# A change to a kernel

A Trainium2 kernel in raw Bass for eight cores. Each change is traced through the code before it is run; then its result is given, and at the end why.

## The inputs

From the reference program:

~~~python
kernel_name = 'mk_recurrent_d1_jaxref_1024_4e6351'
~~~

The reference program's inputs, by name, type and shape, before any split over the cores:

~~~text
L0_attn_x: float32 [2, 8192, 1024]
L0_attn_Wq: float32 [1024, 1024]
L0_attn_bq: float32 [1024]
L0_attn_Wk: float32 [1024, 1024]
L0_attn_bk: float32 [1024]
L0_attn_Wv: float32 [1024, 1024]
L0_attn_bv: float32 [1024]
L0_attn_Wo: float32 [1024, 1024]
L0_attn_bo: float32 [1024]
L0_ffn_W_fc: float32 [4096, 1024]
L0_ffn_ln_w: float32 [4096]
L0_ffn_ln_b: float32 [4096]
L0_ffn_W_proj: float32 [1024, 4096]
~~~

## The kernel

This version passes the check below. Parts that the changes do not touch are left out, as marked.

~~~python
import numpy as np
from contextlib import ExitStack
import ml_dtypes
import concourse.bass as bass
import concourse.mybir as mybir
F32 = mybir.dt.float32
BF16 = mybir.dt.bfloat16
AF = mybir.ActivationFunctionType
ALU = mybir.AluOpType
AXX = mybir.AxisListType.X
D = 1024
HP = 8
FF = 4096
HCN = FF // 128
SEQ = 8192
NG = SEQ // 512
OWN = SEQ // 4
LN_EPS = 1e-5
ABS_EPS = 1e-6
def build():
# ... lines 21 to 36 left out
    tabk = inp("tabk", [NG, 128, 4096], BF16)
# ... lines 38 to 47 left out
    def sb(name, shape, dt=F32):
        return es.enter_context(nc.sbuf_tensor(name, shape, dt))
    S = nc.alloc_semaphore
    identb = sb("identb", [128, 128], BF16)
    ones_f = sb("ones_f", [128, 128])
    epscol = sb("epscol", [128, 1])
    ones_b = sb("ones_b", [128, 128], BF16)
# ... lines 55 to 68 left out
    pb = [es.enter_context(nc.psum_tensor(f"pb{i}", [128, 512], F32)) for i in range(4)]
    esA = ExitStack()
    sbA = lambda name, shape, dt=F32: esA.enter_context(nc.sbuf_tensor(name, shape, dt))
    ind_s = sbA("ind_s", [128, 1024], BF16)
    sq = [sbA(f"sq{i}", [128, 1024], BF16) for i in range(2)]
    kr = [sbA(f"kr{i}", [128, 1024], BF16) for i in range(2)]
    kab = [sbA(f"kab{i}", [128, 1024], BF16) for i in range(2)]
    Vst = [sbA(f"Vst{i}", [128, 8 * 4 * 192], BF16) for i in range(2)]
    Wv_sb = sbA("Wv_sb", [128, 8 * D], BF16)
    xnT = [sbA(f"xnT{i}", [128, 8 * 512], BF16) for i in range(2)]
    Wq_sb = sbA("Wq_sb", [128, 8 * D], BF16)
    xo = [sbA(f"xo{i}", [128, 8 * 512], BF16) for i in range(2)]
    xt = sbA("xt", [128, 4 * D])
    Wk_sb = sbA("Wk_sb", [128, 8 * D], BF16)
    gt = [sbA(f"gt{i}", [128, D]) for i in range(2)]
    xnb = [sbA(f"xnb{i}", [128, D], BF16) for i in range(2)]
    gjunk = sbA("gjunk", [128, D], BF16)
# ... lines 86 to 91 stand in the diff
    rst = [sbA(f"rst{i}", [128, 4]) for i in range(2)]
    esA.close()
    esW = ExitStack()
    acc1 = esW.enter_context(nc.sbuf_tensor("acc1", [128, D], F32))
    acc0 = esW.enter_context(nc.sbuf_tensor("acc0", [128, D], F32))
    zb = [esW.enter_context(nc.sbuf_tensor(f"zb{i}", [128, D], F32)) for i in range(3)]
    wo_sb = esW.enter_context(nc.sbuf_tensor("wo_sb", [128, 8 * D], BF16))
    esB = ExitStack()
# ... lines 100 to 111 left out
    cx = [sbB(f"cx{i}", [128, 512]) for i in range(2)]
    ey = [sbB(f"ey{i}", [128, 512]) for i in range(2)]
    esB.close()
    esD = ExitStack()
    sbD = lambda name, shape, dt=F32: esD.enter_context(nc.sbuf_tensor(name, shape, dt))
    wpp = sbD("wpp", [128, HCN * D], BF16)
    hT = [sbD(f"hT{i}", [128, HCN * 256], BF16) for i in range(2)]
    t1 = [sbD(f"t1{i}", [128, 512]) for i in range(2)]
# ... lines 120 to 126 stand in the diff
    negmu = sbD("negmu", [128, 16])
    varc = sbD("varc", [128, 16])
    rstdc = sbD("rstdc", [128, 16])
    bob = sbD("bob", [128, D])
    esD.close()
    esW.close()
    s_const = S("const_by_gpsimd")
    q_const = S("q_const")
    q_c0 = S("q_const_of_projections")
# ... lines 136 to 146 left out
    s_xo = S("own_xnT_kept")
    q_xn = S("q_xn")
    q_tab = [S("q_tab0"), S("q_tab1")]
    s_k = S("qk_projected")
    s_kev = S("qk_copied")
    s_m = S("rope_products")
    s_rope = S("rotated")
    s_sq = S("squared")
# ... lines 155 to 161 stand in the diff
    q_g = [S("q_g0"), S("q_g1")]
    s_gabs = S("gabs_summed")
    s_gd = S("gamma_dve")
    s_gp = S("gamma_pe")
    s_bd = S("bound_dve")
    s_bp = S("bound_pe")
    s_ba = S("bound_act")
    q_kv = [S(f"q_kv{i}") for i in range(4)]
# ... lines 170 to 174 left out
    s_ue = S("unit_copied")
# ... lines 176 to 193 left out
    s_hqa = S("h2_summed")
    s_hr = S("h_sums_folded")
# ... lines 196 to 198 left out
    s_sd = S("h_stats_dve")
# ... lines 200 to 207 left out
    KU = lambda g, p: 4 * g + 4 * (g // 4) + p
# ... lines 209 to 212 left out
    G0 = [0]
    for q, s in UNITS:
        G0.append(G0[-1] + NST[s])
    NSTEP = G0[-1]
# ... lines 217 to 221 left out
    STEPS = [(u, q, s, parts) for u, (q, s) in enumerate(UNITS) for parts in parts_of(s)]
# ... lines 223 to 228 left out
    for G in range(NSTEP):
        u, k = STEPS[G][0], G - G0[STEPS[G][0]]
        at = G + 2 if u == 0 else max(G + 2, G0[u] + 4 + k // 2)
        AV1[at].append(G)
        AV2[at + 1].append(G)
    NB = 4 * HCN
# ... lines 235 to 237 left out
    for G in range(NSTEP):
        k, n = G - G0[STEPS[G][0]], FILL[-1]
        if G < hold or k < 2 or 4 <= k < 7 or len(STEPS[G][3]) == 2:
            more = 0
        elif k < 4:
            more = 2 * k - 2
        else:
            more = 2 if n % 16 < 8 or n % 8 in (0, 3, 6) else 1
        more = min(more, 8 - n % 8, 8 * (NB + 1) - n)
        FILL.append(n + more)
        if more and (n + more) % 8 == 0:
# ... lines 249 to 255 left out
    for u in range(31):
        at = max(at, G0[u + 1] + 2)
# ... lines 258 to 262 left out
    for G in range(NSTEP):
# ... lines 264 to 267 left out
        if not todo:
# ... lines 269 to 271 left out
            elif np_ < HCN and np_ < nf:
# ... lines 273 to 277 left out
        PREP[G] = todo.pop(0)
        if not todo:
            ends.append(G)
    assert len(ORDER) == 64 and not todo
    TILE_AT = [ORDER.index(j) for j in range(64)]
    FREE_AT = {G0[4 * q + 3] + min(16 * r + 15, NST[3] - 1): (q + 1, r) for q in range(7) for r in range(4)}
    tr_ps = [psS[0][:, 0:512].bitcast(BF16), psS[0][:, 512:1024].bitcast(BF16)]
# ... lines 285 to 294 stand in the diff
        e.wait_ge(s_ind, NU)
        e.wait_ge(s_vev, 8 * NG)
        e.wait_ge(s_xo, NG)
        e.wait_ge(s_gabs, 64)
# ... lines 299 to 306 stand in the diff
    def attn_over(e):
        e.wait_ge(s_pv, NSTEP)
        e.wait_ge(s_nr, 12 * 32)
    def ffn1_over(e):
        e.wait_ge(s_f, 4 * HCN)
        e.wait_ge(s_zc, 4 * HCN)
        for i in range(4):
# ... lines 314 to 318 left out
    def sync_program(e):
# ... lines 320 to 324 left out
        def load_tab(t):
            s, r = divmod(t, 5)
            if t >= 2:
                e.wait_ge(s_rope, 4 * (t - 1))
            src = tabq[s] if r == 4 else tabk[4 * s + r]
            e.dma_start(out=tab[t % 2][:], in_=src).then_inc(q_tab[t % 2], 16)
        def store_k(g, p):
# ... lines 332 to 338 stand in the diff
                        in_=Vst[g % 2][:].rearrange("p (q c v) -> p q c v", q=8, c=4)).then_inc(q_vo[g % 2], 16)
        for sub in range(4):
            load_x(0, sub)
        e.dma_start(out=bkc[:], in_=bk_c).then_inc(q_c0, 16)
        e.dma_start(out=bqc[:], in_=bq_c).then_inc(q_c0, 16)
        load_tab(0)
        e.dma_start(out=ind_s[:], in_=ind_i).then_inc(q_c0, 16)
        for sub in range(4):
            load_x(1, sub)
        load_tab(1)
        for g in range(NG):
            t = g + g // 4
            store_k(g, 0)
            if g + 2 < NG:
# ... lines 353 to 355 left out
            if g + 2 < NG:
# ... lines 357 to 362 left out
            if g == NG - 1:
# ... lines 364 to 377 left out
                        in_=K_dram[q, :, 2048 * r:2048 * (r + 1)]).then_inc(q_kv[r], 16)
            e.dma_start(out=Vsb[:, 16 * 192 * r:16 * 192 * (r + 1)],
                        in_=V_dram[q, :, 16 * 192 * r:16 * 192 * (r + 1)]).then_inc(q_kv[r], 16)
        e.wait_ge(s_xn, 4 * NG)
        e.wait_ge(s_tr, 4 * NG)
        e.wait_ge(s_k, KU(NG - 1, 3) + 1)
        e.wait_ge(s_gabs, 64)
# ... lines 385 to 392 stand in the diff
        for tt in range(4):
            e.dma_start(out=xn5[:, 4096 * tt:4096 * (tt + 1)], in_=xn_dram[tt]).then_inc(q_xt, 16)
        for G in range(NSTEP):
            for n in BLOCKS_AT.get(G, []):
                hc, tt = divmod(n, 4)
                e.wait_ge(s_zc, n + 1)
                e.dma_start(out=z_dram[hc, :, tt * 512:(tt + 1) * 512], in_=zst[n % 4][:]).then_inc(q_z[n % 4], 16)
# ... lines 400 to 422 left out
    def gpsimd_program(e):
# ... lines 424 to 435 left out
        e.memset(ones_f[:], 1.0)
        e.memset(ones_b[:], 1.0)
# ... lines 438 to 445 left out
        for g in range(NG):
            s, k = divmod(g, 4)
# ... lines 448 to 451 left out
            e.tensor_copy(out=xo[s % 2][:].rearrange("p (f t) -> p f t", f=8)[:, :, 128 * k:128 * (k + 1)],
                          in_=xnT[g % 2][:].rearrange("p (f t) -> p f t", f=8)[:, :, 0:128]).then_inc(s_xo, 1)
# ... lines 454 to 481 left out
        def load_z(k):
            b, i = divmod(k, 8)
# ... lines 484 to 492 left out
    def tensor_program(e):
        e.wait_ge(s_const, 2)
        def transpose_x(g, sub):
# ... lines 496 to 499 left out
            for fc in range(8):
                tr = e.transpose(tr_ps[w % 2][:, fc * 128:(fc + 1) * 128], xnb[w % 2][:, fc * 128:(fc + 1) * 128],
                                 identb[:])
            tr.then_inc(s_tr, 1)
        def project_k(g, p):
            u = KU(g, p)
            if p == 0:
                e.wait_ge(s_xev, 4 * (g + 1))
            if g == 0:
                e.wait_ge(q_wk[p], 16)
            if u:
                e.wait_ge(s_kev, 2 * (u - 1) if p == 0 and g % 4 == 0 else 2 * u)
            for ab, bank in ((0, kA), (1, kB)):
                for fc in range(8):
                    c = fc * D + 256 * p + 128 * ab
                    mm = e.matmul(bank, Wk_sb[:, c:c + 128], xnT[g % 2][:, fc * 512:(fc + 1) * 512],
                                  start=(fc == 0), stop=(fc == 7))
            mm.then_inc(s_k, 1)
        def project_q(s, p):
            u = QU(s, p)
            banks = (kA, kB) if p % 2 == 0 else (v0[:], v1[:])
            if p == 0:
                e.wait_ge(s_xo, 4 * (s + 1))
                e.wait_ge(q_wq, 16)
                e.wait_ge(s_kev, 2 * u)
            elif p == 1:
                e.wait_ge(s_vev, 8 * (4 * s + 4) if s < 3 else 8 * (NG - 1))
            else:
                e.wait_ge(s_kev, 2 * (u - 1))
            for ab in range(2):
                for fc in range(8):
                    c = fc * D + 256 * p + 128 * ab
                    mm = e.matmul(banks[ab], Wq_sb[:, c:c + 128], xo[s % 2][:, fc * 512:(fc + 1) * 512],
                                  start=(fc == 0), stop=(fc == 7))
            mm.then_inc(s_k, 1)
        def project_v(g, sub):
# ... lines 536 to 550 stand in the diff
        def norms(u, p, bank):
            e.wait_ge(s_sq, u + 1)
            e.matmul(bank[:], ind_s[:, 128 * p:128 * (p + 1)], sq[u % 2][:, 0:512], start=(p == 0), stop=False)
            e.matmul(bank[:], ind_s[:, 512 + 128 * p:512 + 128 * (p + 1)], sq[u % 2][:, 512:1024],
# ... lines 555 to 568 stand in the diff
            if p == 1:
# ... lines 570 to 577 stand in the diff
        for g in range(2, NG - 1):
            project_k(g, 0)
            if g % 4 == 0:
                norms(QU(g // 4 - 1, 2), 2, qu)
# ... lines 582 to 598 stand in the diff
                s = g // 4
                project_q(s, 0)
                norms(KU(g, 3), 3, ku)
                project_q(s, 1)
                project_q(s, 2)
                if s:
                    e.wait_ge(s_uq, 2 * s)
                norms(QU(s, 0), 0, qu)
# ... lines 607 to 620 stand in the diff
        project_q(3, 3)
        norms(QU(3, 1), 1, qu)
        project_v(g, 0)
        norms(QU(3, 2), 2, qu)
        project_v(g, 1)
        norms(QU(3, 3), 3, qu)
        project_v(g, 2)
        e.wait_ge(s_bd, 2)
        e.matmul(pb[2][:, 0:16], ones_f[0:16, :], udiag[:], start=True, stop=True).then_inc(s_bp, 1)
        e.wait_ge(s_gd, 1)
        e.matmul(pb[3][:, 0:2], ones_f[:], gs2[:], start=True, stop=True).then_inc(s_gp, 1)
        project_v(g, 3)
        e.wait_ge(s_xev, 4 * NG)
        e.wait_ge(s_kev, 2 * NU)
        def scores(G):
# ... lines 636 to 641 stand in the diff
            qc = q * OWN + s * 512
            for kc, a, o in parts:
                w = 512 - 128 * a
                e.matmul(b[:, o:o + w], Ksb[0:64, 128 * kc:128 * (kc + 1)], Q_sb[0:64, qc + 128 * a:qc + 512],
                         start=True, stop=True)
                mm = e.matmul(b[:, 512 + o:512 + o + w], Ksb[64:128, 128 * kc:128 * (kc + 1)],
                              Q_sb[64:128, qc + 128 * a:qc + 512], start=True, stop=True, tile_position=(64, 0))
            mm.then_inc(s_S, 1)
        def weigh(H, kind, second):
            u, q, s, parts = STEPS[H]
            if not second:
                if H == 0:
                    e.wait_ge(s_vev, 8 * NG)
# ... lines 655 to 658 left out
                if H == G0[u] and u:
                    e.wait_ge(s_ue, u)
            P = Pb[H % 5]
            first = H == G0[u] and not second
            for n, (kc, a, o) in enumerate(parts):
                last = H == G0[u + 1] - 1 and second and n == len(parts) - 1
# ... lines 665 to 668 left out
                if kind == 0:
                    e.matmul(oA, wA[0:64], pA[0:64], start=first, stop=last)
                    mm = e.matmul(oB, wB[64:128], pB[64:128], start=first, stop=last, tile_position=(64, 0))
                else:
                    e.matmul(oB, wB[0:64], pB[0:64], start=first, stop=last)
                    mm = e.matmul(oA, wA[64:128], pA[64:128], start=first, stop=last, tile_position=(64, 0))
            mm.then_inc(s_pv if second else s_r1, 1)
        def ffn_low(n, fc):
            hc, tt = divmod(n, 4)
            if fc == 0:
# ... lines 679 to 687 left out
            mm = e.matmul(fps[n % 2][:], wfc[hc % 3][0:64, fc * 128:(fc + 1) * 128],
                          xn5[0:64, tt * 4096 + fc * 512:tt * 4096 + (fc + 1) * 512], start=(fc == 0), stop=False)
            if fc == 7:
                mm.then_inc(s_fl, 1)
        def ffn_high(n, fc):
            hc, tt = divmod(n, 4)
            if fc == 0:
                e.wait_ge(s_fl, n + 1)
            mm = e.matmul(fps[n % 2][:], wfc[hc % 3][64:128, fc * 128:(fc + 1) * 128],
                          xn5[64:128, tt * 4096 + fc * 512:tt * 4096 + (fc + 1) * 512], start=False, stop=(fc == 7),
                          tile_position=(64, 0))
            if fc == 7:
                mm.then_inc(s_f, 1)
        def ffn_slot(k):
            m, fc = divmod(k, 8)
            if m < NB:
                ffn_low(m, fc)
            if m:
                ffn_high(m - 1, fc)
        def c_row(i):
# ... lines 708 to 713 left out
            e.matmul(fps[i % 2][:], ones_f[:], a[:, 512 * (i % 2):512 * (i % 2) + 512],
                     start=True, stop=True).then_inc(s_cp, 1)
        for G in range(NSTEP + 4):
# ... lines 717 to 720 left out
            elif AV1[G] + AV2[G] and AV2[G - 1]:
# ... lines 722 to 732 left out
        def out_proj(k):
            tc, half = divmod(k, 2)
            if k == 0:
                e.wait_ge(q_wo, 16)
            if k % 8 == 0:
                e.wait_ge(s_nr, 12 * (28 + tc // 4 + 1))
            if k >= 2:
                e.wait_ge(s_o, 4 * (k - 2) + 2)
            for cc in range(8):
                mm = e.matmul(wop[half], Q_sb[:, cc * OWN + tc * 128:cc * OWN + (tc + 1) * 128],
                              wo_sb[:, cc * D + half * 512:cc * D + (half + 1) * 512],
                              start=(cc == 0), stop=(cc == 7))
            mm.then_inc(s_wo, 1)
        def ffn_out(k, groups):
            tc, half = divmod(k, 2)
            b = tc // 2
            if groups[0] == 0:
                if k == 0:
                    e.wait_ge(q_w2, 16 * 8)
                if k < 2:
                    e.wait_ge(s_cc, k + 3)
                if k >= 4:
                    e.wait_ge(s_t, 2 * (k - 4) + 1)
            for i in groups:
                if k % 4 == 0:
                    e.wait_ge(s_gelu, 8 * b + i + 1)
                for hc in range(4 * i, 4 * i + 4):
                    c = hc * 256 + (tc % 2) * 128
                    mm = e.matmul(ops[k % 4], hT[b % 2][:, c:c + 128],
                                  wpp[:, hc * D + half * 512:hc * D + (half + 1) * 512],
                                  start=(hc == 0), stop=(hc == HCN - 1))
# ... lines 764 to 790 stand in the diff
        for i in range(8):
            for k in range(4):
                ffn_out(k, [i])
            for k in ([0], [1], [2, 3], [4, 5], [6, 7], [], [], [])[i]:
                sum_squares(k)
            if i == 6:
                stats(0)
                sum_squares(8)
# ... lines 799 to 819 stand in the diff
            e.wait_ge(s_mv, 4 * (g + 1))
            if g:
                e.wait_ge(s_rst, g)
            if g >= 2:
                e.wait_ge(s_xn, 4 * (g - 1))
            e.activation(out=lnv[:], in_=mv[g % 2][:].rearrange("p (s k) -> p s k", k=2)[:, :, 1], func=AF.Ln,
                         bias=epscol[:]).then_inc(s_lnv, 1)
            e.wait_ge(s_lnv, g + 1)
            e.activation(out=rst[g % 2][:], in_=lnv[:], func=AF.Exp, scale=-0.5).then_inc(s_rst, 1)
        def copy_x(g, sub):
            w = 4 * g + sub
            e.wait_ge(s_tr, w + 1)
            if sub == 0 and g >= 2:
                e.wait_ge(s_xo, g - 1)
            e.copy(out=xnT[g % 2][:].rearrange("p (f t) -> p f t", f=8)[:, :, sub * 128:(sub + 1) * 128],
                   in_=tr_ps[w % 2].rearrange("p (f t) -> p f t", f=8)).then_inc(s_xev, 1)
        def copy_qk(u, p, banks, bias):
            e.wait_ge(s_k, u + 1)
            if u >= 2:
                e.wait_ge(s_m, u - 1)
            for ab in range(2):
                e.activation(out=kab[u % 2][:, 512 * ab:512 * (ab + 1)], in_=banks[ab], func=AF.Identity,
                             bias=bias[:, 2 * p + ab:2 * p + ab + 1]).then_inc(s_kev, 1)
        def copy_v(g, sub):
            v = 4 * g + sub
# ... lines 845 to 854 stand in the diff
                e.wait_ge(s_gabs, j)
            e.activation(out=gjunk[:], in_=gt[j % 2][:], func=AF.Abs, accum_out=gsum[:, j:j + 1]).then_inc(s_gabs, 1)
        rstd(0)
        for sub in range(4):
            copy_x(0, sub)
        e.wait_ge(q_c0, 16 * 3)
        e.wait_ge(s_const, 3)
        copy_qk(KU(0, 0), 0, (kA, kB), bkc)
        rstd(1)
        for p in range(1, 4):
            copy_qk(KU(0, p), p, (kA, kB), bkc)
        for sub in range(4):
# ... lines 867 to 876 stand in the diff
        for g in range(2, NG - 1):
            js = list(GABS[g])
            copy_qk(KU(g, 0), 0, (kA, kB), bkc)
            rstd(g + 1)
# ... lines 881 to 896 stand in the diff
            if g % 4 == 3:
                for p in range(4):
                    copy_qk(QU(g // 4, p), p, (kA, kB) if p % 2 == 0 else (v0[:], v1[:]), bqc)
        g = NG - 1
        for p in range(4):
            copy_qk(KU(g, p), p, (kA, kB), bkc)
        for p in range(4):
            copy_qk(QU(3, p), p, (kA, kB) if p % 2 == 0 else (v0[:], v1[:]), bqc)
        for sub in range(3):
            copy_v(g, sub)
# ... lines 907 to 910 left out
        copy_v(NG - 1, 3)
        e.wait_ge(s_tr, 4 * NG)
# ... lines 913 to 915 left out
        for G in range(NSTEP):
# ... lines 917 to 922 left out
        def gelu(k):
            b, i = divmod(k, 8)
            h = hT[b % 2][:, 1024 * i:1024 * (i + 1)]
            e.wait_ge(q_zb[k % 3], 16 * (k // 3 + 1))
            if i == 0 and b >= 2:
                e.wait_ge(s_pj, 4 * (b - 1))
                e.wait_ge(s_ha, 8 * (b - 1))
            e.activation(out=h, in_=zb[k % 3][:], func=AF.Gelu).then_inc(s_gelu, 1)
            if k == 0:
                e.wait_ge(s_pv, NSTEP)
            if k >= 2:
                e.wait_ge(s_hqa, k - 1)
            e.wait_ge(s_gelu, k + 1)
            e.activation(out=hsq[k % 2][:], in_=h, func=AF.Square).then_inc(s_hsq, 1)
        def rstd_h(b):
            e.wait_ge(s_sd, 4 * (b + 1))
            e.activation(out=varc[:, 2 * b:2 * b + 2], in_=varc[:, 2 * b:2 * b + 2], func=AF.Ln,
                         bias=epscol[:]).then_inc(s_sa, 1)
            e.wait_ge(s_sa, 2 * b + 1)
            e.activation(out=rstdc[:, 2 * b:2 * b + 2], in_=varc[:, 2 * b:2 * b + 2], func=AF.Exp,
                         scale=-0.5).then_inc(s_sa, 1)
        def gate(k):
            tc, half = divmod(k, 2)
            e.wait_ge(s_t, 2 * k + 2)
            if half == 0 and tc >= 2:
                e.wait_ge(q_y[tc % 2], 16 * (tc // 2))
            e.activation(out=out[tc % 2][:, 512 * half:512 * (half + 1)], in_=t1[k % 2][:], func=AF.Tanh,
                         scale=0.5).then_inc(s_si, 1)
        for k in range(8):
            gelu(k)
        e.wait_ge(s_nr, 12 * 32)
# ... lines 954 to 962 stand in the diff
                gelu(8 * b + 13)
            gate(4 * b + 1)
            if more:
                gelu(8 * b + 14)
                gelu(8 * b + 15)
            gate(4 * b + 2)
            gate(4 * b + 3)
    def vector_program(e):
        e.wait_ge(s_const, 2)
        def stats(g):
            for sub in range(4):
                w = 4 * g + sub
                e.wait_ge(q_x[sub], 16 * (g + 1))
                if w >= 4:
                    e.wait_ge(s_mv, w - 3)
                for hf in range(2):
                    e.bn_stats(out=bst[:, 12 * sub + 6 * hf:12 * sub + 6 * hf + 6],
                               in_=xt[:, sub * D + 512 * hf:sub * D + 512 * (hf + 1)]).then_inc(s_bst, 1)
            for sub in range(4):
                w = 4 * g + sub
                e.wait_ge(s_bst, 2 * w + 2)
                if sub == 0 and g >= 2:
                    e.wait_ge(s_rst, g - 1)
                e.bn_aggr(out=mv[g % 2][:, 2 * sub:2 * sub + 2],
                          in_=bst[:, 12 * sub:12 * sub + 12]).then_inc(s_mv, 1)
# ... lines 988 to 994 left out
        def rotate(u, p, t, dst):
            k = kab[u % 2]
            tp = tab[t % 2][:, 1024 * p:1024 * (p + 1)]
            if p == 0:
                e.wait_ge(q_tab[t % 2], 16 * (t // 2 + 1))
            e.wait_ge(s_kev, 2 * u + 2)
            if u:
                e.wait_ge(s_rope, u)
            e.tensor_mul(pa[:].rearrange("p (k t) -> p k t", k=2),
                         k[:, 0:512].rearrange("p (k t) -> p k t", k=1).broadcast_to([128, 2, 512]),
                         tp.rearrange("p (k t) -> p k t", k=2))
            e.tensor_mul(pbb[:, 0:512], k[:, 512:1024], tp[:, 512:1024])
            e.tensor_mul(pbb[:, 512:1024], k[:, 512:1024], tp[:, 0:512]).then_inc(s_m, 1)
            e.wait_ge(s_m, u + 1)
            e.tensor_sub(dst, pa[:].rearrange("p (k t) -> p k t", k=2),
                         pbb[:].rearrange("p (k t) -> p k t", k=2)).then_inc(s_rope, 1)
            e.wait_ge(s_rope, u + 1)
            if u >= 2:
                e.wait_ge(s_ind, u - 1)
# ... lines 1014 to 1022 stand in the diff
        def max_k(g):
            e.wait_ge(s_ind, KU(g, 3) + 1)
            e.reduce_max(uacc[:, 2:3], ku[0:16, :], axis=AXX).then_inc(s_uk, 1)
            e.wait_ge(s_uk, 2 * g + 1)
            e.tensor_max(uacc[:, 0:1], uacc[:, 0:1], uacc[:, 2:3]).then_inc(s_uk, 1)
        def max_q(s):
            e.wait_ge(s_ind, QU(s, 3) + 1)
# ... lines 1030 to 1032 left out
        stats(0)
        for sub in range(4):
            normalise(0, sub)
        stats(1)
# ... lines 1037 to 1044 left out
        stats(2)
# ... lines 1046 to 1054 left out
        for g in range(2, NG):
            more = g + 1 < NG
            if more:
                stats(g + 1)
# ... lines 1059 to 1063 left out
            if more:
# ... lines 1065 to 1067 left out
            if more:
# ... lines 1069 to 1079 left out
        e.wait_ge(s_uk, 2 * NG)
# ... lines 1081 to 1087 left out
        e.reduce_max(bias8[:], pb[2][:, 0:16].rearrange("p (q h) -> p q h", h=2), axis=AXX).then_inc(s_bd, 1)
        e.wait_ge(s_gp, 1)
        e.tensor_scalar(out=thr[:, 0:2], in0=pb[3][:, 0:2], scalar1=0.5 / (D * FF), scalar2=0.5 * ABS_EPS,
# ... lines 1091 to 1096 left out
        def ternary(n, i):
# ... lines 1098 to 1106 left out
            elif i == 1:
                e.tensor_scalar(out=tb[:], in0=wfb[b][:], scalar1=thr[:, 2 + w:3 + w], scalar2=None,
                                op0=ALU.is_lt).then_inc(s_tn, 1)
            elif i == 2 and w == 0:
# ... lines 1111 to 1114 left out
            elif i == 2:
                e.wait_ge(s_tn, c + 2)
                e.tensor_sub(ta[:], ta[:], tb[:]).then_inc(s_tn, 1)
            elif i == 3:
# ... lines 1119 to 1124 left out
            elif i == 4:
# ... lines 1126 to 1131 left out
        def unit_copy(u):
            e.wait_ge(s_pv, G0[u + 1])
# ... lines 1134 to 1136 left out
            e.tensor_copy(out=ey[u % 2][:], in_=cB[:]).then_inc(s_ue, 1)
        def unit_end(u, i):
            q, s = UNITS[u]
            x, y, r = cx[u % 2], ey[u % 2], rs[u % 2]
            k, step = divmod(i - 2, 3)
            c = slice(128 * k, 128 * (k + 1))
            qc = q * OWN + s * 512 + 128 * k
            if i == 0:
                e.wait_ge(s_ue, u + 1)
                e.tensor_copy(out=r[0:64, :], in_=x[64:128, :])
                e.tensor_copy(out=r[64:128, :], in_=y[0:64, :]).then_inc(s_sh, 1)
            elif i == 1:
                e.wait_ge(s_sh, 2 * u + 1)
                e.tensor_copy(out=x[64:128, :], in_=y[64:128, :]).then_inc(s_sh, 1)
            elif step == 0:
                e.wait_ge(s_sh, 2 * u + 2)
                e.reciprocal(out=r[:, c], in_=r[:, c]).then_inc(s_nr, 1)
            elif step == 1:
# ... lines 1155 to 1159 left out
        def ffn_copy(n):
            e.wait_ge(s_f, n + 1)
            if n >= 4:
                e.wait_ge(q_z[n % 4], 16 * (n // 4))
            e.tensor_copy(out=zst[n % 4][:], in_=fps[n % 2][:]).then_inc(s_zc, 1)
        def c_copy(i):
            a = (acc1, acc0)[i // 2]
            e.wait_ge(s_cp, i + 1)
# ... lines 1168 to 1174 stand in the diff
            if u and G == G0[u] + 1:
                unit_copy(u - 1)
            if DIAG[G]:
                kc, a, o = parts[-1]
                i, np2 = parts[0][0] % 4, len(parts)
                e.wait_ge(s_ex, G + 1)
                P = Pb[G % 5][:].rearrange("p (h t) -> p h t", h=2)
                if np2 == 1:
                    P = P[:, :, 0:128]
                    m = masks[:, 128 * i:128 * (i + 1)].rearrange("p (h t) -> p h t", h=1).broadcast_to([128, 2, 128])
                elif a == 3:
# ... lines 1186 to 1203 left out
        def add_h(k):
            b, i = divmod(k, 8)
            h = hT[b % 2][:, 1024 * i:1024 * (i + 1)]
            e.wait_ge(s_gelu, k + 1)
            if i == 0:
                if b:
                    e.wait_ge(s_hr, 2 * b)
                e.tensor_copy(out=hs[:], in_=h).then_inc(s_ha, 1)
            else:
                e.wait_ge(s_ha, k)
                e.tensor_add(hs[:], hs[:], h).then_inc(s_ha, 1)
        def fold(b):
            e.wait_ge(s_ha, 8 * (b + 1))
            if b:
# ... lines 1218 to 1233 stand in the diff
            c = slice(512 * half, 512 * (half + 1))
            t = t1[k % 2]
            e.wait_ge(s_pj, k + 1)
            if k % 4 == 0:
                e.wait_ge(s_sa, 2 * (tc // 2 + 1))
            if k >= 2:
                e.wait_ge(s_o, 4 * (k - 1))
            e.scalar_tensor_tensor(out=t[:], in0=acc1[:, c], scalar=negmu[:, tc:tc + 1], in1=ops[k % 4],
                                   op0=ALU.mult, op1=ALU.add).then_inc(s_t, 1)
            e.wait_ge(s_t, 2 * k + 1)
            e.scalar_tensor_tensor(out=t[:], in0=t[:], scalar=rstdc[:, tc:tc + 1], in1=acc0[:, c],
                                   op0=ALU.mult, op1=ALU.add).then_inc(s_t, 1)
        def gate_out(k):
            tc, half = divmod(k, 2)
            c = slice(512 * half, 512 * (half + 1))
            o, t = out[tc % 2], t1[k % 2]
            e.wait_ge(s_si, k + 1)
            e.scalar_tensor_tensor(out=o[:, c], in0=o[:, c], scalar=1.0, in1=t[:],
                                   op0=ALU.add, op1=ALU.mult).then_inc(s_o, 1)
            e.wait_ge(s_wo, k + 1)
            e.wait_ge(s_o, 4 * k + 1)
            e.tensor_add(t[:], wop[half], bob[:, c]).then_inc(s_o, 1)
            e.wait_ge(s_o, 4 * k + 2)
            e.tensor_mul(o[:, c], o[:, c], t[:]).then_inc(s_o, 1)
            if half == 0:
                e.wait_ge(q_f[tc % 2], 16 * (tc // 2 + 1))
            e.wait_ge(s_o, 4 * k + 3)
            e.scalar_tensor_tensor(out=o[:, c], in0=o[:, c], scalar=0.5, in1=xf[tc % 2][:, c],
                                   op0=ALU.mult, op1=ALU.add).then_inc(s_o, 1)
        for k in range(8):
            add_h(k)
        fold(0)
# ... lines 1266 to 1288 stand in the diff
        block.sync(sync_program)
        block.tensor(tensor_program)
        block.scalar(scalar_program)
        block.vector(vector_program)
        block.gpsimd(gpsimd_program)
    es.close()
    return nc
BF = ml_dtypes.bfloat16
def kv_rows(m):
    rows = []
    for g in range(NG):
# ... lines 1300 to 1302 left out
def own_rows(m):
    return np.concatenate([np.arange((4 * g + m) * 128, (4 * g + m + 1) * 128) for g in range(NG)])
# ... lines 1305 to 1307 left out
def rope_tables(pos):
    i = np.arange(D // 2, dtype=np.float32)
    fc = np.power(np.float32(10000.0), -2.0 * i / np.float32(D)).astype(np.float32)
    n = len(pos) // 512
    ang = pos.astype(np.float32)[None, :] * fc[:, None]
    cs = np.stack([np.cos(ang), np.sin(ang)], axis=0).reshape(2, 4, 128, n, 512)
    return np.ascontiguousarray(cs.transpose(3, 2, 1, 0, 4)).reshape(n, 128, 4096).astype(BF)
def prep_core(inp, c):
    b, m = divmod(c, 4)
# ... lines 1317 to 1353 left out
def kernel(**inputs):
# ... lines 1355 to 1357 left out
    res = run_bass_kernel_spmd(nc, in_maps, core_ids=list(range(8)))
    out = np.zeros((2, SEQ, D), np.float32)
    for c in range(8):
        b, m = divmod(c, 4)
        out[b][own_rows(m)] = res.results[c]["y"]
    return out
~~~

## The check

Each version is built for the chip and then run in the instruction-level simulator with its race detector on. The run must end, and the outputs must be finite and agree with the reference within bounds. A version can fail by a data race, a semaphore race, a deadlock, NaN or inf, wrong values, a read of memory that it has not written, or a refusal by the build. The simulator fills memory that was never written with NaN and refuses most reads of bytes that still belong to an earlier tile. The race detector takes semaphore waits and drains, with what follows from them, as order. Queue order serves between TensorE's matmuls and transposes, except in the row-tile case below; on another engine it does not order a compute instruction's write after an earlier compute instruction's read, whatever the distance. It also counts as data races, when nothing orders them, two engines on one PSUM bank and 32-partition quadrant, reads included; two matmuls from different row tiles of one tiling mode into one bank and quadrant; and two Pool instructions in which different Q7 cores both read or both write the same 16 partitions, the cores being counted from each operand's start partition. A wait on an engine's compute instruction covers its earlier compute instructions. Most reads of SBUF or PSUM bytes last written under another tensor's name are refused, padding included.

## Change 1, to the kernel above

~~~diff
--- before.py
+++ after.py
@@ -86,6 +86,7 @@
     pa = sbA("pa", [128, 1024], BF16)
     pbb = sbA("pbb", [128, 1024], BF16)
     tab = [sbA(f"tab{i}", [128, 4096], BF16) for i in range(2)]
+    kr += [sbA(f"kr{i}", [128, 1024], BF16) for i in (2, 3)]
     bst = sbA("bst", [128, 4 * 2 * 6])
     mv = [sbA(f"mv{i}", [128, 8]) for i in range(2)]
     lnv = sbA("lnv", [128, 4])
@@ -120,7 +121,7 @@
     hsq = [sbD(f"hsq{i}", [128, D], BF16) for i in range(2)]
     hs = sbD("hs", [128, D])
     hs1 = sbD("hs1", [128, 256])
-    hq1 = sbD("hq1", [128, 512])
+    hq1 = sbD("hq1", [128, 256])
     xf = [sbD(f"xf{i}", [128, D]) for i in range(2)]
     out = [sbD(f"out{i}", [128, D]) for i in range(2)]
     meanc = sbD("meanc", [128, 16])
@@ -155,7 +156,7 @@
     s_ind = S("norms_summed")
     s_uk = S("k_norms_maxed")
     s_uq = S("q_norms_maxed")
-    q_ko = [S("q_ko0"), S("q_ko1")]
+    q_ko = [S(f"q_ko{i}") for i in range(4)]
     s_v = S("v_projected")
     s_vev = S("v_copied")
     q_vo = [S("q_vo0"), S("q_vo1")]
@@ -285,10 +286,13 @@
     kA, kB = psS[1][:, 0:512], psS[1][:, 512:1024]
     v0, v1 = pb[0], pb[1]
     ku, qu = pb[2], pb[3]
+    def v_banks(g, sub):
+        return (kA, kB) if g == NG - 1 and sub % 2 else (v0[:], v1[:])
     cA, cB = pb[0], pb[1]
     fps = [pb[2], pb[3]]
     ops = [pb[2][:], pb[3][:], psS[0][:, 0:512], psS[0][:, 512:1024]]
-    stp, sqp = pb[0], pb[1][:, 0:512]
+    sqp = [pb[0][:, 0:256], pb[1][:, 0:256]]
+    stp = [pb[0][:, 256:260], pb[1][:, 256:260]]
     wop = [psS[1][:, 0:512], psS[1][:, 512:1024]]
     GABS = [range(0)] * 2 + [range(5 * (g - 2), min(5 * (g - 1), 64)) for g in range(2, NG)]
     def proj_over(e):
@@ -299,8 +303,8 @@
         e.wait_ge(s_uk, 2 * NG)
         e.wait_ge(s_bd, 4)
         e.wait_ge(s_gd, 3)
-        e.wait_ge(q_ko[0], 16 * 32)
-        e.wait_ge(q_ko[1], 16 * 32)
+        for i in range(4):
+            e.wait_ge(q_ko[i], 16 * NG)
         e.wait_ge(q_vo[0], 16 * 8)
         e.wait_ge(q_vo[1], 16 * 8)
         e.wait_ge(q_xn, 16 * 4)
@@ -332,7 +336,7 @@
             n = 4 * g + p
             e.wait_ge(s_rope, KU(g, p) + 1)
             e.dma_start(out=K_dram.rearrange("(r f) p c -> f p r c", f=4)[p][:, :, g * 512:(g + 1) * 512],
-                        in_=kr[n % 2][:].rearrange("p (r c) -> p r c", r=2)).then_inc(q_ko[n % 2], 16)
+                        in_=kr[n % 4][:].rearrange("p (r c) -> p r c", r=2)).then_inc(q_ko[n % 4], 16)
         def store_v(g):
             e.wait_ge(s_vev, 8 * (g + 1))
             e.dma_start(out=V_dram.rearrange("q p (c v) -> p q c v", v=192)[:, :, 4 * g:4 * g + 4, :],
@@ -385,8 +389,9 @@
         for r in range(4):
             if r == 3:
                 store_v(NG - 1)
+            for i in range(4):
+                e.wait_ge(q_ko[i], 16 * 4 * (r + 1))
             for i in range(2):
-                e.wait_ge(q_ko[i], 16 * 8 * (r + 1))
                 e.wait_ge(q_vo[i], 16 * 2 * (r + 1))
             load_kv(0, r)
         proj_over(e)
@@ -536,15 +541,17 @@
             v = 4 * g + sub
             if v == 0:
                 e.wait_ge(q_wv, 16)
-            if v:
+            if g == NG - 1:
+                e.wait_ge(s_vev, 2 * (v - 1) if sub else 2 * v)
+            elif v:
                 e.wait_ge(s_vev, 2 * v)
             if sub == 0 and g and g % 4 == 0:
                 e.wait_ge(s_kev, 2 * (QU(g // 4 - 1, 3) + 1))
             if sub == 0 and g == NG - 1:
                 e.wait_ge(s_kev, 2 * (QU(3, 3) + 1))
             for fc in range(8):
-                for half, bank in ((0, v0), (1, v1)):
-                    mm = e.matmul(bank[:], xnT[g % 2][:, fc * 512 + sub * 128:fc * 512 + (sub + 1) * 128],
+                for half, bank in enumerate(v_banks(g, sub)):
+                    mm = e.matmul(bank, xnT[g % 2][:, fc * 512 + sub * 128:fc * 512 + (sub + 1) * 128],
                                   Wv_sb[:, fc * D + 512 * half:fc * D + 512 * (half + 1)],
                                   start=(fc == 0), stop=(fc == 7))
             mm.then_inc(s_v, 1)
@@ -555,14 +562,16 @@
                      start=False, stop=(p == 3)).then_inc(s_ind, 1)
         for sub in range(4):
             transpose_x(0, sub)
-        for p in range(4):
-            project_k(0, p)
-            if p == 1:
-                e.wait_ge(q_c0, 16 * 3)
-            if p:
-                norms(KU(0, p - 1), p - 1, ku)
+        project_k(0, 0)
+        project_k(0, 1)
+        project_k(0, 2)
+        e.wait_ge(q_c0, 16 * 3)
+        norms(KU(0, 0), 0, ku)
+        project_k(0, 3)
+        norms(KU(0, 1), 1, ku)
         for sub in range(4):
             transpose_x(1, sub)
+        norms(KU(0, 2), 2, ku)
         norms(KU(0, 3), 3, ku)
         for p in range(4):
             project_k(1, p)
@@ -570,8 +579,7 @@
                 e.wait_ge(s_uk, 2)
             if p:
                 norms(KU(1, p - 1), p - 1, ku)
-        for sub in range(4):
-            project_v(0, sub)
+            project_v(0, p)
         for sub in range(4):
             transpose_x(2, sub)
             project_v(1, sub)
@@ -582,17 +590,17 @@
             project_v(g, 0)
             norms(*((QU(g // 4 - 1, 3), 3, qu) if g % 4 == 0 else (KU(g - 1, 3), 3, ku)))
             project_k(g, 1)
+            project_v(g, 1)
             transpose_x(g + 1, 0)
-            project_v(g, 1)
             e.wait_ge(s_uk, 2 * g)
             norms(KU(g, 0), 0, ku)
+            project_k(g, 2)
             transpose_x(g + 1, 1)
-            project_k(g, 2)
             norms(KU(g, 1), 1, ku)
+            project_v(g, 2)
             transpose_x(g + 1, 2)
-            project_v(g, 2)
+            project_k(g, 3)
             transpose_x(g + 1, 3)
-            project_k(g, 3)
             norms(KU(g, 2), 2, ku)
             project_v(g, 3)
             if g % 4 == 3:
@@ -607,14 +615,18 @@
                 project_q(s, 3)
                 norms(QU(s, 1), 1, qu)
         g = NG - 1
-        for p in range(4):
-            project_k(g, p)
-            if p == 1:
-                e.wait_ge(s_uk, 2 * g)
-            norms(*((KU(g, p - 1), p - 1, ku) if p else (KU(g - 1, 3), 3, ku)))
+        project_k(g, 0)
+        norms(KU(g - 1, 3), 3, ku)
+        project_k(g, 1)
+        project_k(g, 2)
+        e.wait_ge(s_uk, 2 * g)
+        norms(KU(g, 0), 0, ku)
+        project_k(g, 3)
+        norms(KU(g, 1), 1, ku)
         project_q(3, 0)
+        norms(KU(g, 2), 2, ku)
+        project_q(3, 1)
         norms(KU(g, 3), 3, ku)
-        project_q(3, 1)
         project_q(3, 2)
         e.wait_ge(s_uq, 6)
         norms(QU(3, 0), 0, qu)
@@ -636,6 +648,8 @@
             u, q, s, parts = STEPS[G]
             if G >= 2:
                 e.wait_ge(s_ex, G - 1)
+            if G == 1:
+                e.wait_ge(s_vev, 8 * NG)
             if parts[0][0] == 16 * s:
                 e.wait_ge(q_kv[s], 32 * (q + 1))
             b = psS[G % 2]
@@ -764,27 +778,22 @@
             if groups[-1] == 7:
                 mm.then_inc(s_pj, 1)
         def sum_squares(k):
-            i = k % 8
+            b, i = divmod(k, 8)
             e.wait_ge(s_hsq, k + 1)
             if k == 0:
                 e.wait_ge(s_ue, 32)
-            elif i == 0:
-                e.wait_ge(s_hr, 2 * (k // 8))
-            e.matmul(sqp, ones_b[:], hsq[k % 2][:, 0:512], start=(i == 0), stop=False)
-            e.matmul(sqp, ones_b[:], hsq[k % 2][:, 512:1024], start=False, stop=(i == 7)).then_inc(s_hqa, 1)
+            elif i == 0 and b >= 2:
+                e.wait_ge(s_sd, 4 * (b - 1))
+            for j in range(4):
+                mm = e.matmul(sqp[b % 2], ones_b[:], hsq[k % 2][:, 256 * j:256 * (j + 1)],
+                              start=(i == 0 and j == 0), stop=(i == 7 and j == 3))
+            mm.then_inc(s_hqa, 1)
         def stats(b):
             e.wait_ge(s_hr, 2 * (b + 1))
-            if b == 0:
-                e.wait_ge(s_ue, 32)
-            else:
-                e.wait_ge(s_sd, 4 * b)
             for t in range(2):
-                c = 2 * b + t
-                e.matmul(stp[:, c:c + 1], hs1[:, 128 * t:128 * (t + 1)], ones_f[:, 0:1], start=True, stop=True)
-                e.matmul(stp[:, 16 + c:17 + c], hq1[:, 128 * t:128 * (t + 1)], ones_f[:, 0:1],
-                         start=True, stop=False)
-                mm = e.matmul(stp[:, 16 + c:17 + c], hq1[:, 256 + 128 * t:256 + 128 * (t + 1)], ones_f[:, 0:1],
-                              start=False, stop=True)
+                e.matmul(stp[b % 2][:, t:t + 1], hs1[:, 128 * t:128 * (t + 1)], ones_f[:, 0:1], start=True, stop=True)
+                mm = e.matmul(stp[b % 2][:, 2 + t:3 + t], hq1[:, 128 * t:128 * (t + 1)], ones_f[:, 0:1],
+                              start=True, stop=True)
             mm.then_inc(s_st, 1)
         out_proj(0)
         out_proj(1)
@@ -799,21 +808,23 @@
                 sum_squares(9)
         sum_squares(10)
         sum_squares(11)
-        out_proj(2)
-        sum_squares(12)
-        sum_squares(13)
-        out_proj(3)
-        sum_squares(14)
-        sum_squares(15)
-        for b in range(1, 8):
-            for i in range(4):
-                ffn_out(4 * b + i, list(range(8)))
-                if i == 1:
-                    stats(b)
-                out_proj(4 * b + i)
-                if b + 1 < 8:
-                    sum_squares(8 * b + 8 + 2 * i)
-                    sum_squares(8 * b + 9 + 2 * i)
+        for k in range(4, 32):
+            b, i = divmod(k, 4)
+            ffn_out(k, list(range(8)))
+            if i == 0:
+                stats(b)
+            if k < 6:
+                out_proj(k - 2)
+                sum_squares(2 * k + 4)
+                sum_squares(2 * k + 5)
+                if k == 5:
+                    out_proj(4)
+            else:
+                out_proj(k - 1)
+            if b + 1 < 8:
+                sum_squares(8 * b + 8 + 2 * i)
+                sum_squares(8 * b + 9 + 2 * i)
+        out_proj(31)
     def scalar_program(e):
         e.wait_ge(s_const, 2)
         def rstd(g):
@@ -845,10 +856,10 @@
             e.wait_ge(s_v, v + 1)
             if sub == 0 and g >= 2:
                 e.wait_ge(q_vo[g % 2], 16 * (g // 2))
-            for half, bank in ((0, v0), (1, v1)):
+            for half, bank in enumerate(v_banks(g, sub)):
                 dst = Vst[g % 2][:].rearrange("p (q c k d) -> p q c k d", q=8, c=4, k=3)
                 e.copy(out=dst[:, 4 * half:4 * half + 4, sub, 0:3:2, :],
-                       in_=bank[:].rearrange("p (q k d) -> p q k d", q=4, k=2)).then_inc(s_vev, 1)
+                       in_=bank.rearrange("p (q k d) -> p q k d", q=4, k=2)).then_inc(s_vev, 1)
         def gabs(j):
             e.wait_ge(q_g[j % 2], 16 * (j // 2 + 1))
             if j:
@@ -867,10 +878,10 @@
             copy_x(1, sub)
         copy_qk(KU(1, 0), 0, (kA, kB), bkc)
         rstd(2)
+        copy_v(0, 0)
         for p in range(1, 4):
             copy_qk(KU(1, p), p, (kA, kB), bkc)
-        for sub in range(4):
-            copy_v(0, sub)
+            copy_v(0, p)
         for sub in range(4):
             copy_x(2, sub)
             copy_v(1, sub)
@@ -881,16 +892,16 @@
             copy_v(g, 0)
             gabs(js[0])
             copy_qk(KU(g, 1), 1, (kA, kB), bkc)
+            copy_v(g, 1)
             copy_x(g + 1, 0)
-            copy_v(g, 1)
-            copy_x(g + 1, 1)
             gabs(js[1])
             copy_qk(KU(g, 2), 2, (kA, kB), bkc)
+            copy_x(g + 1, 1)
+            copy_v(g, 2)
             copy_x(g + 1, 2)
-            copy_v(g, 2)
-            copy_x(g + 1, 3)
             gabs(js[2])
             copy_qk(KU(g, 3), 3, (kA, kB), bkc)
+            copy_x(g + 1, 3)
             copy_v(g, 3)
             for j in js[3:]:
                 gabs(j)
@@ -954,9 +965,12 @@
         for b in range(8):
             more = b + 1 < 8
             if more:
-                for k in range(8, 12):
-                    gelu(8 * b + k)
+                gelu(8 * b + 8)
+                gelu(8 * b + 9)
             rstd_h(b)
+            if more:
+                gelu(8 * b + 10)
+                gelu(8 * b + 11)
             gate(4 * b)
             if more:
                 gelu(8 * b + 12)
@@ -1014,9 +1028,9 @@
             e.tensor_mul(sq[u % 2][:].rearrange("p (k t) -> p k t", k=2), dst, dst).then_inc(s_sq, 1)
         def rotate_k(g, p):
             n = 4 * g + p
-            if n >= 2:
-                e.wait_ge(q_ko[n % 2], 16 * (n // 2))
-            rotate(KU(g, p), p, g + g // 4, kr[n % 2][:].rearrange("p (k t) -> p k t", k=2))
+            if n >= 4:
+                e.wait_ge(q_ko[n % 4], 16 * (n // 4))
+            rotate(KU(g, p), p, g + g // 4, kr[n % 4][:].rearrange("p (k t) -> p k t", k=2))
         def rotate_q(s, p):
             rotate(QU(s, p), p, 5 * s + 4,
                    Q_sb[:].rearrange("p (k f t) -> p f k t", k=2, f=4)[:, p, :, s * 512:(s + 1) * 512])
@@ -1168,7 +1182,7 @@
             e.tensor_copy(out=a[:, 512 * (i % 2):512 * (i % 2) + 512], in_=fps[i % 2][:]).then_inc(s_cc, 1)
         for G in range(NSTEP):
             u, q, s, parts = STEPS[G]
-            if G == G0[1]:
+            if G == 26:
                 proj_over(e)
             for n in BLOCKS_AT.get(G, []):
                 ffn_copy(n)
@@ -1218,16 +1232,16 @@
                 e.wait_ge(s_st, b)
             e.reduce_sum(hs1[:], hs[:].rearrange("p (c t) -> p t c", c=4), axis=AXX).then_inc(s_hr, 1)
             e.wait_ge(s_hqa, 8 * (b + 1))
-            e.tensor_copy(out=hq1[:], in_=sqp).then_inc(s_hr, 1)
+            e.tensor_copy(out=hq1[:], in_=sqp[b % 2]).then_inc(s_hr, 1)
         def h_stats(b):
             c = slice(2 * b, 2 * b + 2)
             e.wait_ge(s_st, b + 1)
-            e.tensor_scalar_mul(meanc[:, c], stp[:, 2 * b:2 * b + 2], 1.0 / FF).then_inc(s_sd, 1)
+            e.tensor_scalar_mul(meanc[:, c], stp[b % 2][:, 0:2], 1.0 / FF).then_inc(s_sd, 1)
             e.wait_ge(s_sd, 4 * b + 1)
             e.tensor_scalar_mul(negmu[:, c], meanc[:, c], -1.0).then_inc(s_sd, 1)
             e.tensor_mul(meanc[:, c], meanc[:, c], meanc[:, c]).then_inc(s_sd, 1)
             e.wait_ge(s_sd, 4 * b + 3)
-            e.scalar_tensor_tensor(out=varc[:, c], in0=stp[:, 16 + 2 * b:18 + 2 * b], scalar=1.0 / (128 * FF),
+            e.scalar_tensor_tensor(out=varc[:, c], in0=stp[b % 2][:, 2:4], scalar=1.0 / (128 * FF),
                                    in1=meanc[:, c], op0=ALU.mult, op1=ALU.subtract).then_inc(s_sd, 1)
         def gate_in(k):
             tc, half = divmod(k, 2)
@@ -1266,23 +1280,18 @@
         for b in range(8):
             more = b + 1 < 8
             if more:
-                for k in range(8, 12):
-                    add_h(8 * b + k)
+                add_h(8 * b + 8)
+                add_h(8 * b + 9)
             h_stats(b)
             gate_in(4 * b)
-            gate_out(4 * b)
-            if more:
-                add_h(8 * b + 12)
-                add_h(8 * b + 13)
-            gate_in(4 * b + 1)
-            gate_out(4 * b + 1)
-            if more:
-                add_h(8 * b + 14)
-                add_h(8 * b + 15)
-            gate_in(4 * b + 2)
-            gate_out(4 * b + 2)
-            gate_in(4 * b + 3)
-            gate_out(4 * b + 3)
+            for i in range(4):
+                if i < 3:
+                    if more:
+                        add_h(8 * b + 10 + 2 * i)
+                    gate_in(4 * b + i + 1)
+                    if more:
+                        add_h(8 * b + 11 + 2 * i)
+                gate_out(4 * b + i)
             if more:
                 fold(b + 1)
     with nc.Block() as block:
~~~

### Trace

1. The hunks, in the diff's order.
 - `kr` grows from two to four [128,1024] BF16 buffers. The new two sit after `tab`.
 - `hq1` shrinks from 512 to 256 columns.
 - `q_ko` becomes four semaphores.
 - `v_banks` sends odd subs of group 15 to `kA, kB`. `sqp` and `stp` become two-entry lists in `pb[0]` and `pb[1]`.
 - `proj_over`, `store_k`, `rotate_k` and the `load_kv` loop use four `q_ko`.
 - `project_v` has new waits and banks; the prologue, the group loop and the last group are reordered on TensorE.
 - `scores(1)` waits on `s_vev`.
 - `sum_squares` does four 256-column matmuls and has a new wait; `stats` does two matmuls per `t`.
 - The final TensorE loop is merged into `for k in range(4, 32)`.
 - ScalarE: `copy_v` banks, copy order, and two Gelus moved after `rstd_h`.
 - VectorE: `rotate_k`, `proj_over` at G == 26, `fold`/`h_stats` operands, and the order of the tail.

2. `kr` space. The growth is 2 × 2048 = 4096 bytes per partition. Lines 55 to 68 hold unseen outer tensors, so the total cannot be formed and fit stays open. Writers: `rotate_k` writes `kr[n % 4]` before `store_k` waits `s_rope`, so the new names are written before they are read.

3. `q_ko` counts. There are 64 stores (n = 0..63), 16 per semaphore, and each increments by 16. `proj_over` waits 16·NG = 256 = 16·16. For r = 0 the load waits 16·4: n = 0..15 gives four stores each, groups 0 to 3. For r = 3 it waits 256. Reuse: n = 4 waits `q_ko[0]` ≥ 16, the store of n = 0; n = 63 waits 16·15, store 59. Only one store per semaphore is in flight, because the next rotate into that slot waits for it. Closed.

4. Prologue. Could `project_k(0,3)` starve? It waits `s_kev` ≥ 6, so copy u = 2 must run; that copy waits `s_m` ≥ 1, from rotate 0. Rotate 2 needs `s_ind` ≥ 1, and `norms(KU(0, 0), 0, ku)` is issued before `project_k(0,3)`. Rotate 3 needs `s_ind` ≥ 2, from `norms(KU(0, 1), 1, ku)`, also issued earlier than the norms that need rotate 3. For group 1, TensorE alternates K p and V p, and ScalarE runs `copy_qk(KU(1,p))` then `copy_v(0,p)`. No cycle in the printed lines.

5. Last group's V banks. v = 60: `s_vev` ≥ 120, all earlier copies. v = 61 writes `kA, kB` and waits 2·60 = 120; the earlier `s_kev` wait `2 * (QU(3, 3) + 1)` at sub 0 frees those banks. v = 62 waits 122, the copy of 60 out of `v0, v1`. v = 63 waits 124, the copy of 61. Does `scores(1)` hit `kB` before copy 63? `e.wait_ge(s_vev, 8 * NG)` at G == 1 closes that, 8·16 = 128 = 2·64.

6. The `proj_over` move to G == 26. `G0` depends on left-out lines, and so does the placement of the B tensors. Whether `unit_copy(0)` writes aliased bytes unordered cannot be settled from the printed lines.

7. Sum of squares. Is the fold over four 256-column blocks right? `hT` is HCN·256 wide and one gelu covers 1024 columns, four hc blocks of 256 tokens, so adding blocks j = 0..3 into one 256-column region sums the hc. `fold` copies 256 columns into `hq1`; `stats` contracts 128 partitions of equal values, which `1.0 / (128 * FF)` undoes. The widths agree.

8. Banks of `sqp`/`stp`. Does a `start=True` in `stats(b)` spoil an open group? The Trainium skill (PSUM) says such a matmul clears the written-bits of the whole bank over its quadrants. `stats(b)` uses bank b % 2, whose group must already be copied (`s_hr` ≥ 2(b+1)); an open group b+1 is in the other bank. Group B ≥ 2 waits `s_sd` ≥ 4(B−1), so `h_stats(B-2)` has read the bank. Placement is sound where the groups run in order.

9. Final TensorE loop by hand. Before it, the printed code issues `sum_squares` 0 to 11: 0 to 7 and 8, 9 in the `for i in range(8)` loop, then 10 and 11. So `s_hqa` can reach 12. The removed block issued `sum_squares(12)` to `sum_squares(15)` before `ffn_out(4, ...)`.
 At k = 4 the new loop first runs `ffn_out(k, list(range(8)))`. There tc = 2, b = 1, and k % 4 == 0, so each group i waits `e.wait_ge(s_gelu, 8 * b + i + 1)`: 9, 10, up to 16 at i = 7.

10. Can `s_gelu` reach 16? In `gelu(k)`, ScalarE does the Gelu, then `if k >= 2: e.wait_ge(s_hqa, k - 1)`, then the Square.
 - `gelu(13)`: its Square waits `s_hqa` ≥ 12, met by `sum_squares(0)`..`(11)`.
 - `gelu(14)`: its Gelu raises `s_gelu` to 15, then its Square waits `s_hqa` ≥ 13.
 - `gelu(15)` lies behind that wait in ScalarE's stream.
 The thirteenth increment belongs to `sum_squares(12)`, now `sum_squares(2 * k + 4)` at k = 4, behind `ffn_out(4)` and `stats(1)` on TensorE. TensorE waits `s_gelu` ≥ 16 with the value at 15; ScalarE waits `s_hqa` ≥ 13 with the value at 12. Neither can move.

11. Could ScalarE be held elsewhere first, or could the order of calls avoid it? ScalarE's tail for b = 0 is gelu 8, 9, `rstd_h(0)`, 10, 11, `gate(0)`, 12, 13, `gate(1)`, 14, 15. `rstd_h(0)` needs `h_stats(0)`, fed by `stats(0)` at i == 6, which TensorE has issued; VectorE's add 8 and 9 precede it and need only gelu 8 and 9. `gate(0)` and `gate(1)` need `gate_in(0)`, `gate_in(1)`, fed by `ffn_out(0)` and `ffn_out(1)`. `gate_out` for k = 0 and 1 needs `s_wo` 1 and 2, from `out_proj(0)` and `out_proj(1)` already issued. Nothing there supplies `s_hqa`; its only printed increment is in `sum_squares`.

12. A second cycle stands behind the first. `stats(1)` at k = 4 waits `s_hr` ≥ 4, whose last increment follows `e.wait_ge(s_hqa, 8 * (b + 1))` = 16 in `fold(1)`, while 12 to 15 are issued after it. Also at k = 4 the tail issues `sum_squares(16)` before 14 and 15; it waits `s_hsq` ≥ 17, and gelu 16's Square needs `s_hqa` ≥ 15 with only 14 available. The order is wrong in three ways.

13. VectorE's tail. `gate_in(1)` now runs before `gate_out(0)`; `t1[k % 2]` differs for 0 and 1, and `gate_in(2)` waits `s_o` ≥ 4, from `gate_out(0)` issued before it. This part closes.

14. Weighing. Steps 2 and 6 stay open on unseen lines and show no fault. Steps 9 and 10 give a wait cycle between TensorE and ScalarE that holds on every schedule. The forecast is a hang at `ffn_out(4)`, with TensorE waiting for the sixteenth Gelu and ScalarE for the thirteenth sum of squares.

Verdict before the run: it deadlocks (chance of passing: 3 in 100).

### Result

The version deadlocked.

~~~text
DeadlockException: Deadlock detected!
simulate(): machine quiescent with 5 timeline(s) still parked — deadlock:
  Core 0: ACT waits for PE, PE waits for ACT.
  Core 0: ACT is stuck at I-23614 (EventSemaphore, just before kernel.py:947): h2_summed (Sem184) is 12 and must be >= 13. PE I-17817 (Matmult, kernel.py:788) would add 1, but comes 23 instructions after I-17794, where PE is stuck; 51 more instructions would add to it.
  Core 0: PE is stuck at I-17794 (EventSemaphore, just before kernel.py:775): gelu_done (Sem181) is 15 and must be >= 16. ACT I-23618 (Activation, kernel.py:941) would add 1, but comes 4 instructions after I-23614, where ACT is stuck; 48 more instructions would add to it.
  Core 0: SP is stuck at I-795 (EventSemaphore, just before kernel.py:423): out_steps (Sem197) is 8 and must be >= 16. DVE I-28365 (TensorScalarPtr, kernel.py:1265) would add 1, but comes 4 instructions after I-28361, where DVE is stuck; 119 more instructions would add to it.
  Core 0: PL is stuck at I-29435 (EventSemaphore, just before kernel.py:491): gelu_done (Sem181) is 15 and must be >= 16. ACT I-23618 (Activation, kernel.py:941) would add 1, but comes 4 instructions after I-23614, where ACT is stuck; 48 more instructions would add to it.
  Core 0: DVE is stuck at I-28361 (EventSemaphore, just before kernel.py:1228): gelu_done (Sem181) is 15 and must be >= 16. ACT I-23618 (Activation, kernel.py:941) would add 1, but comes 4 instructions after I-23614, where ACT is stuck; 48 more instructions would add to it.
~~~

## Trying a fix

Steps 9, 10 and 12 found it: `h2_summed` 12 of 13 at 947, `gelu_done` 15 of 16 at 775. Sums 12 to 15 must precede `ffn_out(4)`. Likewise, for every b, `stats(b)` must follow `out_proj(4 * b - 1)`, since `fold(b)` stands behind that `gate_out`.

~~~diff
--- before.py
+++ after.py
@@ -809,17 +809,13 @@
         sum_squares(10)
         sum_squares(11)
+        out_proj(2)
+        for k in range(12, 16):
+            sum_squares(k)
         for k in range(4, 32):
             b, i = divmod(k, 4)
             ffn_out(k, list(range(8)))
+            out_proj(k - 1)
             if i == 0:
                 stats(b)
-            if k < 6:
-                out_proj(k - 2)
-                sum_squares(2 * k + 4)
-                sum_squares(2 * k + 5)
-                if k == 5:
-                    out_proj(4)
-            else:
-                out_proj(k - 1)
             if b + 1 < 8:
                 sum_squares(8 * b + 8 + 2 * i)
~~~

`s_hqa` can now reach 16 before `ffn_out(4)`, and `out_proj(4 * b - 1)` feeds `gate_out(4 * b - 1)` and then `fold(b)` before `stats(b)` waits. Each projection from 3 to 31 is issued once, and `out_proj(k - 1)` waits only for `gate_out(k - 3)`. The two bank pairs keep their waits. The remaining risk is a race in the reordered tail or wrong values that the hang hid; the attention phase already ran through. Chance of passing: 88 in 100.

The patched version passed the check.

The pass confirms that the new TensorE order ends and gives right values; it was not run on a chip. The patch cures the fault. `out_proj(2)` moves back before `ffn_out(4)`, and `stats(b)` gives up its place directly behind `ffn_out(4 * b)`. Only sum 12 "must precede `ffn_out(4)`"; 13 to 15 must precede `stats(1)`. "For every b" holds from b = 1. "Waits only for `gate_out(k - 3)`" omits `s_nr` at projections 8, 16 and 24.

## Why change 1 failed

The rule comes from the code: each stream passes its waits in order, so an increment placed behind a blocked wait can never release it. Before the change `sum_squares(12)` to `sum_squares(15)` stood ahead of `ffn_out(4, ...)`, and `stats(b)` stood behind `out_proj(4 * b)`. A chip would hang too, since the waits are unsatisfiable dependencies, which the Trainium skill (Debugging Trainium Hangs) lists as a cause of hangs.

The trace in hindsight. Steps 9 and 10 decided it. Step 11's "need only gelu 8 and 9" leaves out that `add_h(8)` also waits `s_hr` ≥ 2, from `fold(0)`, which stands earlier in VectorE's stream; the verdict does not change.

Step 12's "with only 14 available" counts sums 0 to 13, of which 12 and 13 stand behind `stats(1)`, itself blocked, so the number is an upper bound.

The cycles of step 12 were not run alone, and the patched version has neither. One more follows from the printed order and is in no step: `fold(b)` stands behind `gate_out(4 * b - 1)`, which waits for `out_proj(4 * b - 1)`, and the change issued that projection after `stats(b)` for each b from 1 to 7. So step 12's "wrong in three ways" is one short, and step 13's "This part closes" holds for the `t1` buffers only, not for VectorE's tail as a whole. Issuing the missing sums early would have left it in place; the patched version puts the projection first.

Steps 2 and 6 rested on left-out lines. The build reaching simulation settles the space doubt of step 2, and the pass of the patched version, which keeps `if G == 26`, settles step 6 for this check.

To carry over. When a reorder moves a consumer of one semaphore ahead of instructions that release the producer engine's own wait, count both semaphores at the moved wait, including every wait that the producer passes before the needed increment, here the one between its last two increments. Then follow the producer's stream backwards: an earlier wait in it, here the one in `gate_out` ahead of `fold`, may also need an instruction that now comes later.
